# A change to a kernel

A Trainium2 kernel in raw Bass. Each change is traced through the code before it is run; then its result is given, and at the end why.

## The inputs

From the reference program:

~~~python
kernel_name = 'mk_recurrent_d1_jaxref_r8_e8dd9a'
~~~

The reference program's inputs, by name, type and shape:

~~~text
L0_attn_x: float32 [2, 2048, 128]
L0_attn_time_decay: float32 [16, 1]
L0_attn_time_first: float32 [16, 1]
L0_attn_time_mix: float32 [1, 1, 128]
L0_attn_Wk: float32 [128, 128]
L0_attn_Wv: float32 [128, 128]
L0_attn_Wr: float32 [128, 128]
L0_attn_Wo: float32 [128, 128]
L0_ffn_Wg: float32 [128, 8]
L0_ffn_bg: float32 [8]
L0_ffn_W1: float32 [8, 128, 512]
L0_ffn_b1: float32 [8, 512]
L0_ffn_W2: float32 [8, 512, 128]
L0_ffn_b2: float32 [8, 128]
~~~

## The kernel

This version passes the check below.

~~~python
from contextlib import ExitStack
import concourse.bass as bass
from concourse import mybir
F32 = mybir.dt.float32
BF16 = mybir.dt.bfloat16
F16 = mybir.dt.float16
I32 = mybir.dt.int32
ALU = mybir.AluOpType
ACT = mybir.ActivationFunctionType
AX = mybir.AxisListType
P = 128
BATCH, T = 2, 2048
TOK = BATCH * T
NT = TOK // P
BLK = 512
TPB = BLK // P
NB = TOK // BLK
NBB = NB // BATCH
HEADS = 16
HEAD = P // HEADS
E = 8
HID = 512
HC = HID // P
RING = 4
NS = -(-(NT + E - 1) // RING) * RING
TURNS = NS // RING
SPARE = NS * P
STAT = 6
LN_EPS = 1e-5
K_EPS = 1e-16
K_CLAMP = 60.0
TAYLOR = 9
SMALL_DECAY = 0.5
BR = 3 * E
class Steps:
    def __init__(self, eng, sem):
        self.eng, self.sem, self.n = eng, sem, 0
    def link(self, ins):
        ins.then_inc(self.sem, 1)
        self.n = self.n + 1
        self.eng.wait_ge(self.sem, self.n)
def mixture_kernel(nc, x, time_decay, time_first, time_mix, Wk, Wv, Wr, Wo, Wg, bg, W1, b1, W2, b2, out):
    ctx = ExitStack()
    with ctx:
        def sb(name, shape, dt=F32):
            return ctx.enter_context(nc.sbuf_tensor(name, shape, dt))
        def bank(name):
            return ctx.enter_context(nc.psum_tensor(name, [P, BLK], F32))
        def sem(name):
            return ctx.enter_context(nc.semaphore(name))
        xn_rows = nc.dram_tensor("xn_rows", [TOK, P], F32).ap()
        g_rows = nc.dram_tensor("g_rows", [TOK + SPARE, P], F32).ap()
        x_sb = sb("x_sb", [P, NT, P])
        xn_sb = sb("xn_sb", [P, NT, P])
        s_sb = xn_sb
        xnT = sb("xnT", [P, BATCH, T + 1])
        xmT = sb("xmT", [P, TOK])
        kT = sb("kT", [P, TOK])
        vT = sb("vT", [P, TOK])
        rT = sb("rT", [P, TOK])
        g_sb = kT[:, :].rearrange("p (n d) -> p n d", d=P)
        w1 = sb("w1", [P, E, HID])
        w2 = sb("w2", [P, E * HC, P])
        wnat = sb("wnat", [P, 4, P])
        wT = sb("wT", [P, 4, P])
        wg = sb("wg", [P, E])
        bgb = sb("bgb", [P, E])
        bias_nat = sb("bias_nat", [P, (E * HID + E * P) // P])
        bias_r = sb("bias_r", [P, 2, (E * HID + E * P) // P])
        bias_part = sb("bias_part", [P, 3, (E * HID + E * P) // P], BF16)
        bias_mat = sb("bias_mat", [BR, HID + P], BF16)
        tmix = sb("tmix", [P, 1])
        omt = sb("omt", [P, 1])
        tdec = sb("tdec", [P, 1])
        tfir = sb("tfir", [P, 1])
        dec = sb("dec", [P, 1])
        small = sb("small", [P, 1])
        large = sb("large", [P, 1])
        ydec = sb("ydec", [P, 1])
        minus_over_n = sb("minus_over_n", [P, TAYLOR])
        ytab = sb("ytab", [P, TAYLOR])
        ser = sb("ser", [P, 1])
        a_exp = sb("a_exp", [P, 1])
        a = sb("a", [P, 1])
        ef = sb("ef", [P, 1])
        ident = sb("ident", [P, P])
        upper = sb("upper", [P, P], BF16)
        ones = sb("ones", [P, P], BF16)
        keep = sb("keep", [P, NB])
        stats = sb("stats", [P, NT, STAT])
        msum = sb("msum", [P, NT])
        mdif = sb("mdif", [P, NT])
        var = sb("var", [P, NT])
        std = sb("std", [P, NT])
        rstd = sb("rstd", [P, NT])
        newt = sb("newt", [P, NT])
        nbias = sb("nbias", [P, NT])
        logit = sb("logit", [P, NT, E])
        lmax = sb("lmax", [P, NT])
        first = sb("first", [P, E])
        wsel = sb("wsel", [P, NT, E])
        wmax = sb("wmax", [P, NT])
        oh = sb("oh", [P, E, NT], BF16)
        going = sb("going", [P, E, NT])
        tot = sb("tot", [P, E, NT])
        incl = sb("incl", [P, E, NT])
        excl = sb("excl", [P, E, NT])
        cnt_i = sb("cnt_i", [P, 2, E], I32)
        tiles_f = sb("tiles_f", [P, E])
        one8 = sb("one8", [P, E])
        end_t = sb("end_t", [P, E])
        base_s = sb("base_s", [P, E])
        posw = sb("posw", [P, E, NT])
        pos = sb("pos", [P, NT])
        pos_i = sb("pos_i", [P, 3, NT], I32)
        hi_f = sb("hi_f", [P, NT])
        lo_f = sb("lo_f", [P, NT])
        iota_s = sb("iota_s", [P, NS])
        padrow = sb("padrow", [P, NS])
        iota_h = sb("iota_h", [P, P], F16)
        tokc = sb("tokc", [P, NT])
        ohlo = sb("ohlo", [P, NT, P], F16)
        ohhi = sb("ohhi", [P, 2, NT, NS], F16)
        inv = sb("inv", [P, 2, NS])
        gidx_f = sb("gidx_f", [P, NS])
        pad_f = sb("pad_f", [P, 2, NS])
        gidx = sb("gidx", [P, NS], I32)
        sidx = sb("sidx", [P, NS], I32)
        ecmp = sb("ecmp", [P, NS, E])
        esum = sb("esum", [P, NS])
        etab = sb("etab", [P, NS], I32)
        row_i = sb("row_i", [BR, 2], I32)
        row_e = sb("row_e", [BR, 1])
        sel = sb("sel", [BR, NS], BF16)
        gi = sb("gi", [P, RING], I32)
        si = sb("si", [P, RING], I32)
        xg = [sb(f"xg{j}", [P, P]) for j in range(RING)]
        xgT = [sb(f"xgT{j}", [P, P]) for j in range(2)]
        sel_t = [sb(f"sel_t{j}", [BR, P], BF16) for j in range(RING)]
        w1e = [sb(f"w1e{j}", [P, HID]) for j in range(2)]
        w2e = [sb(f"w2e{j}", [P, HID]) for j in range(2)]
        sgm = [sb(f"sgm{j}", [P, P]) for j in range(2)]
        gout = [sb(f"gout{j}", [P, P]) for j in range(RING)]
        zk = sb("zk", [P, BLK + 1])
        zkv = sb("zkv", [P, BLK + 1])
        ohhi_f = ohhi[:, :, :, :].rearrange("p a n s -> p (a n s)").bitcast(F32)
        hidT = [ohhi_f[:, m * HID:(m + 1) * HID] for m in range(2)]
        rw = sb("rw", [P, BLK])
        ohlo_f = ohlo[:, :, :].rearrange("p n s -> p (n s)").bitcast(F32)
        den, rden, num, signum = (ohlo_f[:, m * BLK:(m + 1) * BLK] for m in range(4))
        psX, psH0, psH1, psT0, psT1, psY, psS, psG = [bank(f"ps{i}") for i in range(8)]
        psH, psT = [psH0, psH1], [psT0, psT1]
        psXg, psYe = [psX, psT0], [psY, psT1]
        ld_x = [sem("ld_x0"), sem("ld_x1")]
        ld_proj = sem("ld_proj")
        ld_small = sem("ld_small")
        ld_w1 = sem("ld_w1")
        ld_w2 = sem("ld_w2")
        bias_rows_in = sem("bias_rows_in")
        consts = sem("consts")
        pool_step = sem("pool_step")
        dve_step = sem("dve_step")
        act_step = sem("act_step")
        bias_split = sem("bias_split")
        dec_ready = sem("dec_ready")
        omt_ready = sem("omt_ready")
        wT_ps = sem("wT_ps")
        wT_ready = sem("wT_ready")
        var_ready = sem("var_ready")
        std_ready = sem("std_ready")
        ln_ready = sem("ln_ready")
        xn_pool = sem("xn_pool")
        xn_dve = sem("xn_dve")
        xn_stored = sem("xn_stored")
        xnT_ps = sem("xnT_ps")
        xnT_ready = sem("xnT_ready")
        mixed_a = sem("mixed_a")
        xm_ready = sem("xm_ready")
        gates = sem("gates")
        oh_ready = sem("oh_ready")
        prefix_ready = sem("prefix_ready")
        onehots = sem("onehots")
        inv_ps = sem("inv_ps")
        idx_ready = sem("idx_ready")
        experts_ready = sem("experts_ready")
        kvr_ps = [sem("k_ps"), sem("v_ps"), sem("r_ps")]
        kvr_out = [sem("k_out"), sem("v_out"), sem("r_out")]
        gidx_staged = sem("gidx_staged")
        sidx_staged = sem("sidx_staged")
        gathered = [sem(f"gathered{j}") for j in range(RING)]
        scattered = [sem(f"scattered{j}") for j in range(RING)]
        xgT_ps = sem("xgT_ps")
        layer1_in = sem("layer1_in")
        hid_ps = sem("hid_ps")
        hid_ready = sem("hid_ready")
        w2e_ready = sem("w2e_ready")
        y_ps = sem("y_ps")
        sgm_ready = sem("sgm_ready")
        g_ready = sem("g_ready")
        sig_ready = sem("sig_ready")
        k_capped = sem("k_capped")
        k_ready = sem("k_ready")
        den_ready = sem("den_ready")
        den_eps = sem("den_eps")
        rw_ready = sem("rw_ready")
        s_ps = sem("s_ps")
        s_ready = sem("s_ready")
        g_loaded = [sem("g_loaded0"), sem("g_loaded1")]
        prod_ready = sem("prod_ready")
        out_pool = sem("out_pool")
        out_dve = sem("out_dve")
        stored = sem("stored")
        NCONST = 15
        x_v = x.rearrange("b (n p) d -> p (b n) d", p=P)
        out_v = out.rearrange("b (n p) d -> p (b n) d", p=P)
        xn_v = xn_rows.rearrange("(n p) d -> p n d", p=P)
        g_v = g_rows[0:TOK, :].rearrange("(n p) d -> p n d", p=P)
        HALF = NT // 2
        block = ctx.enter_context(nc.Block())
        @block.sync
        def _(sp):
            for b in range(BATCH):
                sp.dma_start(x_sb[:, b * HALF:(b + 1) * HALF, :],
                             x_v[:, b * HALF:(b + 1) * HALF, :]).then_inc(ld_x[b], 16)
            sp.wait_ge(ld_small, 16 * 7)
            sp.wait_ge(ld_proj, 16 * 4)
            sp.dma_start(w1[:, :, :], W1.rearrange("e d h -> d e h")).then_inc(ld_w1, 16)
            sp.dma_start(w2[:, :, :], W2.rearrange("e (c p) d -> p (e c) d", p=P)).then_inc(ld_w2, 16)
            sp.wait_ge(bias_split, 1)
            n1 = E * HID // P
            for j in range(3):
                rows = bias_mat[j * E:(j + 1) * E, :]
                sp.dma_start(rows[:, 0:HID].rearrange("e (p c) -> e p c", c=n1),
                             bias_part[:, j, 0:n1]).then_inc(bias_rows_in, 16)
                sp.dma_start(rows[:, HID:].rearrange("e (p c) -> e p c", c=E),
                             bias_part[:, j, n1:]).then_inc(bias_rows_in, 16)
            for b in range(BATCH):
                sp.wait_ge(xn_pool, NBB * (b + 1))
                sp.wait_ge(xn_dve, NBB * (b + 1))
                sp.dma_start(xn_v[:, b * HALF:(b + 1) * HALF, :],
                             xn_sb[:, b * HALF:(b + 1) * HALF, :]).then_inc(xn_stored, 16)
            for j in range(RING):
                sp.wait_ge(scattered[j], 16 * TURNS)
            sp.wait_ge(rw_ready, NB)
            for b in range(BATCH):
                sp.dma_start(g_sb[:, b * HALF:(b + 1) * HALF, :],
                             g_v[:, b * HALF:(b + 1) * HALF, :]).then_inc(g_loaded[b], 16)
            for c in range(NB):
                if c % 2:
                    sp.wait_ge(out_pool, c // 2 + 1)
                else:
                    sp.wait_ge(out_dve, c // 2 + 1)
                sp.dma_start(out_v[:, c * TPB:(c + 1) * TPB, :],
                             g_sb[:, c * TPB:(c + 1) * TPB, :]).then_inc(stored, 16)
            sp.wait_ge(stored, 16 * NB)
        @block.gpsimd
        def _(pool):
            g = nc.gpsimd
            step = Steps(pool, pool_step)
            step.link(g.memset(ident[:, :], 0.0))
            g.affine_select(out=ident[:, :], in_=ident[:, :], compare_op=ALU.not_equal, fill=1.0, base=0,
                            pattern=[[-1, P]], channel_multiplier=1).then_inc(consts, 1)
            step.link(g.memset(upper[:, :], 1.0))
            g.affine_select(out=upper[:, :], in_=upper[:, :], compare_op=ALU.is_gt, fill=0.0, base=0,
                            pattern=[[1, P]], channel_multiplier=-1).then_inc(consts, 1)
            g.memset(ones[:, :], 1.0).then_inc(consts, 1)
            step.link(g.memset(keep[:, :], 1.0))
            g.memset(keep[:, :].rearrange("p (b k) -> p b k", b=BATCH)[:, :, 0], 0.0).then_inc(consts, 1)
            step.link(g.memset(going[:, :, :], 1.0))
            g.memset(going[:, :, 0], 0.0).then_inc(consts, 1)
            g.memset(one8[:, :], 1.0).then_inc(consts, 1)
            g.memset(xnT[:, :, 0], 0.0).then_inc(consts, 1)
            for n in range(1, TAYLOR + 1):
                last = g.memset(minus_over_n[:, n - 1:n], -1.0 / n)
            last.then_inc(consts, 1)
            g.iota(first[:, :], pattern=[[-1, E]], base=E, channel_multiplier=0,
                   allow_small_or_imprecise_dtypes=True).then_inc(consts, 1)
            g.iota(iota_h[:, :], pattern=[[1, P]], base=0, channel_multiplier=0,
                   allow_small_or_imprecise_dtypes=True).then_inc(consts, 1)
            g.iota(iota_s[:, :], pattern=[[1, NS]], base=0, channel_multiplier=0,
                   allow_small_or_imprecise_dtypes=True).then_inc(consts, 1)
            g.iota(tokc[:, :], pattern=[[P, NT]], base=-TOK // 2, channel_multiplier=1,
                   allow_small_or_imprecise_dtypes=True).then_inc(consts, 1)
            g.iota(padrow[:, :], pattern=[[P, NS]], base=TOK, channel_multiplier=1,
                   allow_small_or_imprecise_dtypes=True).then_inc(consts, 1)
            g.iota(row_i[:, 0:1], pattern=[[0, 1]], base=0, channel_multiplier=1).then_inc(consts, 1)
            g.memset(zk[:, :], 0.0)
            g.memset(zkv[:, :], 0.0).then_inc(consts, 1)
            pool.wait_ge(ln_ready, 1)
            for k in range(NB):
                for j in range(2):
                    n = k * TPB + j
                    last = g.tensor_scalar(xn_sb[:, n, :], x_sb[:, n, :], rstd[:, n:n + 1], nbias[:, n:n + 1],
                                           ALU.mult, ALU.add)
                last.then_inc(xn_pool, 1)
            def gather(s_i, j, count=None):
                g.tensor_copy(gi[:, j:j + 1], gidx[:, bass.ds(s_i * RING + j, 1)]).then_inc(gidx_staged, 1)
                pool.wait_ge(xn_stored, 16 * BATCH)
                pool.wait_ge(gidx_staged, count)
                g.indirect_dma_start(xg[j][:, :], None, xn_rows,
                                     bass.IndirectOffsetOnAxis(gi[:, j:j + 1], 0)).then_inc(gathered[j], 16)
            def scatter(s_i, j):
                count = s_i * RING + (j + 1)
                pool.wait_ge(g_ready, count)
                g.tensor_copy(si[:, j:j + 1], sidx[:, bass.ds(s_i * RING + j, 1)]).then_inc(sidx_staged, 1)
                pool.wait_ge(idx_ready, 1)
                pool.wait_ge(sidx_staged, count)
                g.indirect_dma_start(g_rows, bass.IndirectOffsetOnAxis(si[:, j:j + 1], 0), gout[j][:, :],
                                     None).then_inc(scattered[j], 16)
            pool.wait_ge(idx_ready, 1)
            pool.wait_ge(xn_stored, 16 * BATCH)
            g.tensor_copy(gi[:, :], gidx[:, 0:RING]).then_inc(pool_step, 1)
            pool.wait_ge(pool_step, step.n + 1)
            for j in range(RING):
                g.indirect_dma_start(xg[j][:, :], None, xn_rows,
                                     bass.IndirectOffsetOnAxis(gi[:, j:j + 1], 0)).then_inc(gathered[j], 16)
            def turn(i, first=False, last=False):
                for j in range(RING):
                    if not last:
                        pool.wait_ge(xgT_ps, i * RING + (j + 1))
                        gather(i + 1, j, count=i * RING + (j + 1))
                    if j >= 2:
                        scatter(i, j - 2)
                    elif not first:
                        scatter(i - 1, j + 2)
            turn(0, first=True)
            with pool.Fori(1, TURNS - 1) as i:
                turn(i)
            turn(TURNS - 1, last=True)
            for j in range(2, RING):
                scatter(TURNS - 1, j)
            for c in range(1, NB, 2):
                pool.wait_ge(prod_ready, c + 1)
                g.tensor_tensor(g_sb[:, c * TPB:(c + 1) * TPB, :], g_sb[:, c * TPB:(c + 1) * TPB, :],
                                x_sb[:, c * TPB:(c + 1) * TPB, :], ALU.add).then_inc(out_pool, 1)
        @block.vector
        def _(dve):
            v = nc.vector
            step = Steps(dve, dve_step)
            for b in range(BATCH):
                dve.wait_ge(ld_x[b], 16)
                for n in range(b * HALF, (b + 1) * HALF):
                    last = v.bn_stats(stats[:, n, :], x_sb[:, n, :])
            step.link(last)
            dve.wait_ge(ld_small, 16 * 7)
            dve.wait_ge(consts, NCONST)
            v.tensor_scalar(omt[:, :], tmix[:, :], -1.0, 1.0, ALU.mult, ALU.add).then_inc(omt_ready, 1)
            step.link(v.tensor_copy(bias_part[:, 0, :], bias_nat[:, :]))
            step.link(v.tensor_tensor(bias_r[:, 0, :], bias_nat[:, :], bias_part[:, 0, :], ALU.subtract))
            step.link(v.tensor_copy(bias_part[:, 1, :], bias_r[:, 0, :]))
            step.link(v.tensor_tensor(bias_r[:, 1, :], bias_r[:, 0, :], bias_part[:, 1, :], ALU.subtract))
            v.tensor_copy(bias_part[:, 2, :], bias_r[:, 1, :]).then_inc(bias_split, 1)
            dve.wait_ge(dec_ready, 1)
            step.link(v.tensor_scalar(ydec[:, :], dec[:, :], SMALL_DECAY, None, ALU.min))
            v.tensor_scalar(small[:, :], dec[:, :], SMALL_DECAY, None, ALU.is_le)
            step.link(v.tensor_scalar(ytab[:, :], minus_over_n[:, :], ydec[:, 0:1], None, ALU.mult))
            v.tensor_scalar(large[:, :], small[:, :], -1.0, 1.0, ALU.mult, ALU.add)
            step.link(v.tensor_scalar(ser[:, :], ytab[:, TAYLOR - 1:TAYLOR], 1.0, None, ALU.add))
            for n in range(TAYLOR - 1, 0, -1):
                step.link(v.tensor_scalar(ser[:, :], ser[:, :], ytab[:, n - 1:n], 1.0, ALU.mult, ALU.add))
            step.link(v.tensor_tensor(ser[:, :], ser[:, :], small[:, :], ALU.mult))
            step.link(v.scalar_tensor_tensor(out=a[:, :], in0=a_exp[:, :], scalar=large[:, 0:1],
                                             in1=ser[:, :], op0=ALU.mult, op1=ALU.add))
            v.tensor_tensor(msum[:, :], stats[:, :, 1], stats[:, :, 4], ALU.add)
            step.link(v.tensor_tensor(mdif[:, :], stats[:, :, 1], stats[:, :, 4], ALU.subtract))
            v.tensor_tensor(var[:, :], stats[:, :, 2], stats[:, :, 5], ALU.add)
            step.link(v.scalar_tensor_tensor(out=newt[:, :], in0=mdif[:, :], scalar=0.25, in1=mdif[:, :],
                                             op0=ALU.mult, op1=ALU.mult))
            step.link(v.scalar_tensor_tensor(out=var[:, :], in0=var[:, :], scalar=1.0 / P, in1=newt[:, :],
                                             op0=ALU.mult, op1=ALU.add))
            ins = v.tensor_scalar(var[:, :], var[:, :], LN_EPS, None, ALU.add)
            ins.then_inc(var_ready, 1)
            dve.wait_ge(var_ready, 1)
            dve.wait_ge(std_ready, 1)
            step.link(v.reciprocal(rstd[:, :], std[:, :]))
            step.link(v.tensor_tensor(newt[:, :], rstd[:, :], rstd[:, :], ALU.mult))
            step.link(v.tensor_tensor(newt[:, :], newt[:, :], var[:, :], ALU.mult))
            step.link(v.tensor_scalar(newt[:, :], newt[:, :], -0.5, 1.5, ALU.mult, ALU.add))
            step.link(v.tensor_tensor(rstd[:, :], rstd[:, :], newt[:, :], ALU.mult))
            ins = v.scalar_tensor_tensor(out=nbias[:, :], in0=msum[:, :], scalar=-0.5, in1=rstd[:, :],
                                         op0=ALU.mult, op1=ALU.mult)
            ins.then_inc(ln_ready, 1)
            dve.wait_ge(ln_ready, 1)
            def mix_shifted(k):
                dve.wait_ge(mixed_a, k + 1)
                b, c = divmod(k, NBB)
                if c:
                    dve.wait_ge(xnT_ready, k + 1)
                v.scalar_tensor_tensor(out=xmT[:, k * BLK:(k + 1) * BLK], in0=xnT[:, b, c * BLK:(c + 1) * BLK],
                                       scalar=omt[:, 0:1], in1=xmT[:, k * BLK:(k + 1) * BLK],
                                       op0=ALU.mult, op1=ALU.add).then_inc(xm_ready, 1)
            for k in range(NB):
                for j in range(2, TPB):
                    n = k * TPB + j
                    last = v.tensor_scalar(xn_sb[:, n, :], x_sb[:, n, :], rstd[:, n:n + 1], nbias[:, n:n + 1],
                                           ALU.mult, ALU.add)
                last.then_inc(xn_dve, 1)
                if k >= 2:
                    if k == 2:
                        dve.wait_ge(omt_ready, 1)
                    mix_shifted(k - 2)
            mix_shifted(NB - 2)
            mix_shifted(NB - 1)
            dve.wait_ge(gates, NB)
            gate_ps = psG[:, 0:NT * E].rearrange("p (n e) -> p n e", e=E)
            step.link(v.tensor_tensor(logit[:, :, :], gate_ps, bgb[:, :].unsqueeze(1).to_broadcast([P, NT, E]),
                                      ALU.add))
            step.link(v.tensor_reduce(lmax[:, :], logit[:, :, :], AX.X, ALU.max))
            step.link(v.tensor_tensor(wsel[:, :, :], logit[:, :, :],
                                      lmax[:, :].unsqueeze(2).to_broadcast([P, NT, E]), ALU.is_equal))
            step.link(v.tensor_tensor(wsel[:, :, :], wsel[:, :, :],
                                      first[:, :].unsqueeze(1).to_broadcast([P, NT, E]), ALU.mult))
            step.link(v.tensor_reduce(wmax[:, :], wsel[:, :, :], AX.X, ALU.max))
            ins = v.tensor_tensor(oh[:, :, :].rearrange("p e n -> p n e"), wsel[:, :, :],
                                  wmax[:, :].unsqueeze(2).to_broadcast([P, NT, E]), ALU.is_equal)
            ins.then_inc(oh_ready, 1)
            dve.wait_ge(oh_ready, 1)
            dve.wait_ge(prefix_ready, 1)
            EN = E * NT
            flat = lambda t: t[:, :, :].rearrange("p e n -> p (e n)")
            step.link(v.tensor_copy(flat(tot), psS[:, EN:2 * EN]))
            step.link(v.tensor_tensor_scan(flat(incl), flat(going), flat(tot), 0.0, ALU.mult, ALU.add))
            v.tensor_tensor(flat(excl), flat(incl), flat(tot), ALU.subtract)
            step.link(v.tensor_scalar(cnt_i[:, 0, :], incl[:, :, NT - 1], float(P - 1), None, ALU.add))
            step.link(v.tensor_scalar(cnt_i[:, 1, :], cnt_i[:, 0, :], 7, None, ALU.logical_shift_right))
            step.link(v.tensor_copy(tiles_f[:, :], cnt_i[:, 1, :]))
            step.link(v.tensor_tensor_scan(end_t[:, :], one8[:, :], tiles_f[:, :], 0.0, ALU.mult, ALU.add))
            step.link(v.tensor_tensor(base_s[:, :], end_t[:, :], tiles_f[:, :], ALU.subtract))
            step.link(v.tensor_scalar(base_s[:, :], base_s[:, :], float(P), None, ALU.mult))
            step.link(v.tensor_tensor(flat(posw), psS[:, 0:EN], flat(excl), ALU.add))
            step.link(v.tensor_tensor(posw[:, :, :], posw[:, :, :],
                                      base_s[:, :].unsqueeze(2).to_broadcast([P, E, NT]), ALU.add))
            step.link(v.tensor_tensor(posw[:, :, :], posw[:, :, :], oh[:, :, :], ALU.mult))
            step.link(v.tensor_reduce(pos[:, :], posw[:, :, :].rearrange("p e n -> p n e"), AX.X, ALU.add))
            step.link(v.tensor_copy(pos_i[:, 0, :], pos[:, :]))
            v.tensor_scalar(pos_i[:, 1, :], pos_i[:, 0, :], 7, None, ALU.logical_shift_right)
            step.link(v.tensor_scalar(pos_i[:, 2, :], pos_i[:, 0, :], P - 1, None, ALU.bitwise_and))
            v.tensor_copy(hi_f[:, :], pos_i[:, 1, :])
            step.link(v.tensor_copy(lo_f[:, :], pos_i[:, 2, :]))
            step.link(v.tensor_tensor(ohhi[:, 1, :, :], iota_s[:, :].unsqueeze(1).to_broadcast([P, NT, NS]),
                                      hi_f[:, :].unsqueeze(2).to_broadcast([P, NT, NS]), ALU.is_equal))
            v.tensor_tensor(ohhi[:, 0, :, :], ohhi[:, 1, :, :],
                            tokc[:, :].unsqueeze(2).to_broadcast([P, NT, NS]), ALU.mult)
            for n in range(NT):
                last = v.tensor_scalar(ohlo[:, n, :], iota_h[:, :], lo_f[:, n:n + 1], None, ALU.is_equal)
            last.then_inc(onehots, 1)
            step.link(v.tensor_tensor(ecmp[:, :, :], iota_s[:, :].unsqueeze(2).to_broadcast([P, NS, E]),
                                      end_t[:, :].unsqueeze(1).to_broadcast([P, NS, E]), ALU.is_ge))
            step.link(v.tensor_reduce(esum[:, :], ecmp[:, :, :], AX.X, ALU.add))
            step.link(v.tensor_scalar(row_i[:, 1:2], row_i[:, 0:1], E - 1, None, ALU.bitwise_and))
            step.link(v.tensor_copy(row_e[:, :], row_i[:, 1:2]))
            v.tensor_scalar(sel[:, :], esum[0:BR, :], float(E - 1), row_e[:, 0:1], ALU.min, ALU.is_equal)
            v.tensor_scalar(etab[:, :], esum[:, :], float(E - 1), None, ALU.min).then_inc(experts_ready, 1)
            def cap_keys(b):
                dve.wait_ge(kvr_out[0], NBB * (b + 1))
                v.tensor_scalar(kT[:, b * T:(b + 1) * T], kT[:, b * T:(b + 1) * T], K_CLAMP, None,
                                ALU.min).then_inc(k_capped, 1)
            cap_keys(0)
            dve.wait_ge(inv_ps, 1)
            step.link(v.tensor_copy(inv[:, :, :].rearrange("p a s -> p (a s)"), psG[:, 0:2 * NS]))
            step.link(v.scalar_tensor_tensor(out=gidx_f[:, :], in0=inv[:, 1, :], scalar=float(TOK // 2),
                                             in1=inv[:, 0, :], op0=ALU.mult, op1=ALU.add))
            v.tensor_copy(gidx[:, :], gidx_f[:, :])
            step.link(v.tensor_tensor(pad_f[:, 0, :], inv[:, 1, :], padrow[:, :], ALU.mult))
            step.link(v.tensor_tensor(pad_f[:, 1, :], padrow[:, :], pad_f[:, 0, :], ALU.subtract))
            v.tensor_tensor(sidx[:, :], pad_f[:, 1, :], gidx_f[:, :], ALU.add).then_inc(idx_ready, 1)
            cap_keys(1)
            def gate_rows(i, j, reused):
                dve.wait_ge(sgm_ready, i * RING + (j + 1))
                if reused:
                    dve.wait_ge(scattered[j], i * 16)
                v.tensor_tensor(gout[j][:, :], psYe[j % 2][:, 0:P], sgm[j % 2][:, :],
                                ALU.mult).then_inc(g_ready, 1)
            def copy_w2(i, j):
                e = dve.value_load(etab[0:1, bass.ds(i * RING + j, 1)], min_val=0, max_val=E - 1)
                v.tensor_copy(w2e[j % 2][:, :], w2[:, bass.ds(e * HC, HC), :].rearrange("p c d -> p (c d)")
                              ).then_inc(w2e_ready, 1)
            def attend(i, part_no):
                q = i - 1
                here = bass.ds(q * BLK, BLK)
                step.n = step0 + q * LOOP_STEPS + done[0]
                if part_no == 0:
                    v.tensor_scalar(zkv[:, 0:1], zkv[:, BLK:BLK + 1], keep[:, bass.ds(q, 1)], None, ALU.mult)
                    v.tensor_scalar(zk[:, 0:1], zk[:, BLK:BLK + 1], keep[:, bass.ds(q, 1)], None, ALU.mult)
                    step.link(v.tensor_tensor(vT[:, here], kT[:, here], vT[:, here], ALU.mult))
                    step.link(v.tensor_tensor_scan(zk[:, 1:BLK + 1], a[:, 0:1].to_broadcast([P, BLK]),
                                                   kT[:, here], zk[:, 0:1], ALU.mult, ALU.add))
                    v.scalar_tensor_tensor(out=den[:, :], in0=kT[:, here], scalar=ef[:, 0:1],
                                           in1=zk[:, 0:BLK], op0=ALU.mult, op1=ALU.add).then_inc(den_ready, 1)
                    done[0] += 2
                elif part_no == 1:
                    step.link(v.tensor_tensor_scan(zkv[:, 1:BLK + 1], a[:, 0:1].to_broadcast([P, BLK]),
                                                   vT[:, here], zkv[:, 0:1], ALU.mult, ALU.add))
                    step.link(v.scalar_tensor_tensor(out=num[:, :], in0=vT[:, here], scalar=ef[:, 0:1],
                                                     in1=zkv[:, 0:BLK], op0=ALU.mult, op1=ALU.add))
                    dve.wait_ge(sig_ready, i)
                    v.tensor_tensor(signum[:, :], num[:, :], rT[:, here], ALU.mult)
                    done[0] += 2
                else:
                    half = slice((part_no - 2) * BLK // 2, (part_no - 1) * BLK // 2)
                    if part_no == 2:
                        dve.wait_ge(den_eps, i)
                    step.link(v.reciprocal(rden[:, half], den[:, half]))
                    if part_no == 2 and not isinstance(i, int):
                        dve.wait_ge(s_ps, i - 1)
                    last = v.tensor_tensor(rw[:, half], signum[:, half], rden[:, half], ALU.mult)
                    if part_no == 3:
                        last.then_inc(rw_ready, 1)
                    done[0] += 1
            LOOP_STEPS = 6
            done = [0]
            step0 = step.n
            def turn(i, first=False, last=False, attends=False):
                done[0] = 0
                for j in range(RING):
                    if attends:
                        attend(i, j)
                    if j:
                        gate_rows(i, j - 1, reused=not first)
                    elif not first:
                        gate_rows(i - 1, RING - 1, reused=not isinstance(i, int) or i > 1)
                    if j < RING - 1:
                        copy_w2(i, j + 1)
                    elif not last:
                        copy_w2(i + 1, 0)
            dve.wait_ge(ld_w2, 16)
            copy_w2(0, 0)
            turn(0, first=True)
            dve.wait_ge(k_ready, BATCH)
            dve.wait_ge(kvr_out[1], NB)
            turn(1, attends=True)
            with dve.Fori(2, TURNS - 1) as i:
                turn(i, attends=True)
            turn(TURNS - 1, last=True)
            gate_rows(TURNS - 1, RING - 1, reused=True)
            dve.wait_ge(s_ready, NB)
            for c in range(NB):
                if c % NBB == 0:
                    dve.wait_ge(g_loaded[c // NBB], 16)
                cols = slice(c * TPB, (c + 1) * TPB)
                v.tensor_tensor(g_sb[:, cols, :], g_sb[:, cols, :], s_sb[:, cols, :],
                                ALU.mult).then_inc(prod_ready, 1)
                if c % 2 == 0:
                    dve.wait_ge(prod_ready, c + 1)
                    v.tensor_tensor(g_sb[:, cols, :], g_sb[:, cols, :], x_sb[:, cols, :],
                                    ALU.add).then_inc(out_dve, 1)
        @block.scalar
        def _(act):
            s = nc.scalar
            act.dma_start(tmix[:, :], time_mix.rearrange("a b d -> d (a b)")).then_inc(ld_small, 16)
            act.dma_start(bgb[:, :], bg.rearrange("(o e) -> o e", o=1).to_broadcast([P, E])).then_inc(ld_small, 16)
            act.dma_start(wg[:, :], Wg).then_inc(ld_small, 16)
            act.dma_start(bias_nat[:, 0:E * HID // P],
                          b1.rearrange("e h -> (e h)").rearrange("(p c) -> p c", p=P)).then_inc(ld_small, 16)
            act.dma_start(bias_nat[:, E * HID // P:],
                          b2.rearrange("e h -> (e h)").rearrange("(p c) -> p c", p=P)).then_inc(ld_small, 16)
            act.dma_start(tdec[:, :], time_decay.to_broadcast([HEADS, HEAD])).then_inc(ld_small, 16)
            act.dma_start(tfir[:, :], time_first.to_broadcast([HEADS, HEAD])).then_inc(ld_small, 16)
            for t, w in enumerate((Wk, Wv, Wr, Wo)):
                act.dma_start(wnat[:, t, :], w).then_inc(ld_proj, 16)
            act.wait_ge(ld_small, 16 * 7)
            s.activation(dec[:, :], tdec[:, :], ACT.Exp).then_inc(act_step, 1)
            s.activation(ef[:, :], tfir[:, :], ACT.Exp)
            act.wait_ge(act_step, 1)
            s.activation(a_exp[:, :], dec[:, :], ACT.Exp, scale=-1.0).then_inc(dec_ready, 1)
            act.wait_ge(wT_ps, 1)
            s.copy(wT[:, :, :].rearrange("p t d -> p (t d)"), psX[:, :]).then_inc(wT_ready, 1)
            act.wait_ge(var_ready, 1)
            s.activation(std[:, :], var[:, :], ACT.Sqrt).then_inc(std_ready, 1)
            for k in range(NB):
                b, c = divmod(k, NBB)
                act.wait_ge(xnT_ps, k + 1)
                s.copy(xnT[:, b, 1 + c * BLK:1 + (c + 1) * BLK], psT[k % 2][:, :]).then_inc(xnT_ready, 1)
                s.mul(xmT[:, k * BLK:(k + 1) * BLK], psT[k % 2][:, :], tmix[:, 0:1]).then_inc(mixed_a, 1)
            def kvr(k):
                here = bass.ds(k * BLK, BLK)
                for t, (dst, ps) in enumerate(((kT, psH0), (vT, psH1), (rT, psY))):
                    act.wait_ge(kvr_ps[t], k + 1)
                    s.copy(dst[:, here], ps[:, :]).then_inc(kvr_out[t], 1)
            with act.Fori(0, NB) as k:
                kvr(k)
            def exp_k(b):
                act.wait_ge(k_capped, b + 1)
                s.activation(kT[:, b * T:(b + 1) * T], kT[:, b * T:(b + 1) * T], ACT.Exp).then_inc(k_ready, 1)
            def layer1_inputs(i, j):
                e = act.value_load(etab[0:1, bass.ds(i * RING + j, 1)], min_val=0, max_val=E - 1)
                s.copy(w1e[j % 2][:, :], w1[:, bass.ds(e, 1), :].rearrange("p o h -> p (o h)"))
                s.copy(sel_t[j][:, :], sel[:, bass.ds(i * RING + j, 1)].to_broadcast([BR, P]))
                act.wait_ge(xgT_ps, i * RING + (j + 1))
                s.copy(xgT[j % 2][:, :], psXg[j % 2][:, 0:P]).then_inc(layer1_in, 1)
            def relu(i, j):
                act.wait_ge(hid_ps, i * RING + (j + 1))
                s.activation(hidT[j % 2][:, :], psH[j % 2][:, :], ACT.Relu).then_inc(hid_ready, 1)
            def sigmoid_y(i, j):
                act.wait_ge(y_ps, i * RING + (j + 1))
                if not isinstance(i, int) or i * RING + j >= 2:
                    act.wait_ge(g_ready, i * RING + (j - 1))
                s.activation(sgm[j % 2][:, :], psYe[j % 2][:, 0:P], ACT.Sigmoid).then_inc(sgm_ready, 1)
            def copy_s(i):
                act.wait_ge(s_ps, i - 1)
                s.copy(s_sb[:, bass.ds((i - 2) * TPB, TPB), :], psS[:, :].rearrange("p (n d) -> p n d", d=P)
                       ).then_inc(s_ready, 1)
            def turn(i, first=False, last=False, attends=False, projects=False):
                for j in range(RING):
                    if j < RING - 1:
                        layer1_inputs(i, j + 1)
                    elif not last:
                        layer1_inputs(i + 1, 0)
                    relu(i, j)
                    if attends and j == 0:
                        here = bass.ds((i - 1) * BLK, BLK)
                        s.activation(rT[:, here], rT[:, here], ACT.Sigmoid).then_inc(sig_ready, 1)
                    if attends and j == 1:
                        act.wait_ge(den_ready, i)
                        s.activation(den[:, :], den[:, :], ACT.Copy, bias=K_EPS).then_inc(den_eps, 1)
                    if projects and j == 2:
                        copy_s(i)
                    if j:
                        sigmoid_y(i, j - 1)
                    elif not first:
                        sigmoid_y(i - 1, RING - 1)
            act.wait_ge(experts_ready, 1)
            act.wait_ge(ld_w1, 16)
            exp_k(0)
            act.wait_ge(inv_ps, 1)
            layer1_inputs(0, 0)
            exp_k(1)
            turn(0, first=True)
            act.wait_ge(kvr_out[2], NB)
            act.wait_ge(xn_stored, 16 * BATCH)
            turn(1, attends=True)
            with act.Fori(2, TURNS - 1) as i:
                turn(i, attends=True, projects=True)
            turn(TURNS - 1, last=True, projects=True)
            sigmoid_y(TURNS - 1, RING - 1)
        @block.tensor
        def _(pe):
            t = nc.tensor
            pe.wait_ge(consts, NCONST)
            pe.wait_ge(ld_proj, 16 * 4)
            for m in range(4):
                last = t.transpose(psX[:, m * P:(m + 1) * P], wnat[:, m, :], ident[:, :])
            last.then_inc(wT_ps, 1)
            def logits(k):
                b, c = divmod(k, NBB)
                pe.wait_ge(xnT_ready, k + 1)
                for j in range(TPB):
                    n = k * TPB + j
                    c0 = 1 + c * BLK + j * P
                    last = t.matmul(psG[:, n * E:(n + 1) * E], xnT[:, b, c0:c0 + P], wg[:, :],
                                    start=True, stop=True)
                last.then_inc(gates, 1)
            for k in range(NB):
                pe.wait_ge(xn_pool, k + 1)
                pe.wait_ge(xn_dve, k + 1)
                if k >= 2:
                    pe.wait_ge(mixed_a, k - 1)
                for j in range(TPB):
                    last = t.transpose(psT[k % 2][:, j * P:(j + 1) * P], xn_sb[:, k * TPB + j, :], ident[:, :])
                last.then_inc(xnT_ps, 1)
                if k == 1:
                    pe.wait_ge(ld_small, 16 * 7)
                if k:
                    logits(k - 1)
            logits(NB - 1)
            pe.wait_ge(wT_ready, 1)
            def kvr(k, first=False):
                pe.wait_ge(xm_ready, k + 1)
                for m, ps in enumerate((psH0, psH1, psY)):
                    if not first:
                        pe.wait_ge(kvr_out[m], k)
                    t.matmul(ps[:, :], wT[:, m, :], xmT[:, bass.ds(k * BLK, BLK)],
                             start=True, stop=True).then_inc(kvr_ps[m], 1)
            def prefix():
                pe.wait_ge(oh_ready, 1)
                EN = E * NT
                ohf = oh[:, :, :].rearrange("p e n -> p (e n)")
                t.matmul(psS[:, 0:EN], upper[:, :], ohf, start=True, stop=True)
                t.matmul(psS[:, EN:2 * EN], ones[:, :], ohf, start=True, stop=True).then_inc(prefix_ready, 1)
            kvr(0, first=True)
            prefix()
            with pe.Fori(1, NB - 2) as k:
                kvr(k)
            pe.wait_ge(onehots, 1)
            for n in range(NT):
                last = t.matmul(psG[:, 0:2 * NS].rearrange("p (a s) -> p a s", a=2), ohlo[:, n, :],
                                ohhi[:, :, n, :], start=(n == 0), stop=(n == NT - 1))
            last.then_inc(inv_ps, 1)
            for k in range(NB - 2, NB):
                kvr(k)
            def transpose_rows(i, j):
                pe.wait_ge(gathered[j], (i + 1) * 16)
                t.transpose(psXg[j % 2][:, 0:P], xg[j][:, :], ident[:, :]).then_inc(xgT_ps, 1)
            def layer1(i, j):
                pe.wait_ge(layer1_in, i * RING + (j + 1))
                for c in range(HC):
                    cols = slice(c * P, (c + 1) * P)
                    t.matmul(psH[j % 2][:, cols], w1e[j % 2][:, cols], xgT[j % 2][:, :], start=True, stop=False)
                    last = t.matmul(psH[j % 2][:, cols], bias_mat[:, cols], sel_t[j][:, :],
                                    start=False, stop=True)
                last.then_inc(hid_ps, 1)
            def layer2(i, j):
                pe.wait_ge(w2e_ready, i * RING + (j + 1))
                pe.wait_ge(hid_ready, i * RING + (j + 1))
                for c in range(HC):
                    cols = slice(c * P, (c + 1) * P)
                    t.matmul(psYe[j % 2][:, 0:P], hidT[j % 2][:, cols], w2e[j % 2][:, cols],
                             start=(c == 0), stop=False)
                t.matmul(psYe[j % 2][:, 0:P], sel_t[j][:, :], bias_mat[:, HID:],
                         start=False, stop=True).then_inc(y_ps, 1)
            def project(i):
                pe.wait_ge(rw_ready, i - 1)
                if not isinstance(i, int) or i > 2:
                    pe.wait_ge(s_ready, i - 2)
                for j in range(TPB):
                    last = t.matmul(psS[:, j * P:(j + 1) * P], rw[:, j * P:(j + 1) * P], wT[:, 3, :],
                                    start=True, stop=True)
                last.then_inc(s_ps, 1)
            def turn(i, first=False, last=False, projects=False):
                for j in range(RING):
                    if j < RING - 1:
                        transpose_rows(i, j + 1)
                    elif not last:
                        transpose_rows(i + 1, 0)
                    layer1(i, j)
                    if j:
                        layer2(i, j - 1)
                    elif not first:
                        layer2(i - 1, RING - 1)
                    if projects and j == 1:
                        project(i)
            pe.wait_ge(bias_rows_in, 16 * 6)
            for m in range(3):
                pe.wait_ge(kvr_out[m], NB)
            transpose_rows(0, 0)
            turn(0, first=True)
            turn(1)
            turn(2, projects=True)
            with pe.Fori(3, TURNS - 1) as i:
                turn(i, projects=True)
            turn(TURNS - 1, last=True, projects=True)
            layer2(TURNS - 1, RING - 1)
_INS = ['L0_attn_x', 'L0_attn_time_decay', 'L0_attn_time_first', 'L0_attn_time_mix', 'L0_attn_Wk', 'L0_attn_Wv',
        'L0_attn_Wr', 'L0_attn_Wo', 'L0_ffn_Wg', 'L0_ffn_bg', 'L0_ffn_W1', 'L0_ffn_b1', 'L0_ffn_W2', 'L0_ffn_b2']
def kernel(**inputs):
    import numpy as _np
    import concourse.bacc as _bacc
    from concourse import mybir as _mybir
    from concourse.bass_utils import run_bass_kernel_spmd as _run
    nc = _bacc.Bacc("TRN2", target_bir_lowering=False, num_devices=1)
    arrays, args = {}, []
    for name in _INS:
        arr = _np.ascontiguousarray(inputs[name])
        arrays[f"in_{name}"] = arr
        args.append(nc.dram_tensor(f"in_{name}", arr.shape, _mybir.dt.from_np(arr.dtype), kind="ExternalInput").ap())
    args.append(nc.dram_tensor("out_x", (BATCH, T, P), F32, kind="ExternalOutput").ap())
    mixture_kernel(nc, *args)
    r = _run(nc, [arrays], core_ids=[0])
    return r.results[0]["out_x"]
~~~

## The check

Each version is built for the chip and then run in the instruction-level simulator with its race detector on. The run must end, and the outputs must be finite and agree with the reference within bounds. A version can fail by a data race, a semaphore race, a deadlock, NaN or inf, wrong values, a read of memory that it has not written, or a refusal by the build. The simulator fills memory that was never written with NaN and refuses most reads of bytes that still belong to an earlier tile. The race detector takes semaphore waits and drains, with what follows from them, as order. Queue order serves between TensorE's matmuls and transposes, except in the row-tile case below; on another engine it does not order a compute instruction's write after an earlier compute instruction's read, whatever the distance. It also counts as data races, when nothing orders them, two engines on one PSUM bank and 32-partition quadrant, reads included; two matmuls from different row tiles of one tiling mode into one bank and quadrant; and two Pool instructions in which different Q7 cores both read or both write the same 16 partitions, the cores being counted from each operand's start partition. A wait on an engine's compute instruction covers its earlier compute instructions. Most reads of SBUF or PSUM bytes last written under another tensor's name are refused, padding included.

## Change 1, to the kernel above

~~~diff
--- before.py
+++ after.py
@@ -193,7 +193,7 @@
         layer1_in = sem("layer1_in")
         hid_ps = sem("hid_ps")
         hid_ready = sem("hid_ready")
-        w2e_ready = sem("w2e_ready")
+        sel_ready = sem("sel_ready")
         y_ps = sem("y_ps")
         sgm_ready = sem("sgm_ready")
         g_ready = sem("g_ready")
@@ -293,18 +293,28 @@
                     last = g.tensor_scalar(xn_sb[:, n, :], x_sb[:, n, :], rstd[:, n:n + 1], nbias[:, n:n + 1],
                                            ALU.mult, ALU.add)
                 last.then_inc(xn_pool, 1)
-            def gather(s_i, j, count=None):
-                g.tensor_copy(gi[:, j:j + 1], gidx[:, bass.ds(s_i * RING + j, 1)]).then_inc(gidx_staged, 1)
+            def counted(count):
+                return count if isinstance(count, int) else pool.compute_val(count)
+            def stage_gather(i, j):
+                pool.wait_ge(xgT_ps, i * RING + (j + 2))
+                g.tensor_copy(gi[:, j:j + 2], gidx[:, bass.ds((i + 1) * RING + j, 2)]).then_inc(gidx_staged, 1)
+            def gather(i, j):
+                staged = counted(i * 2 + (j // 2 + 1))
                 pool.wait_ge(xn_stored, 16 * BATCH)
-                pool.wait_ge(gidx_staged, count)
+                pool.wait_ge(gidx_staged, staged)
                 g.indirect_dma_start(xg[j][:, :], None, xn_rows,
                                      bass.IndirectOffsetOnAxis(gi[:, j:j + 1], 0)).then_inc(gathered[j], 16)
-            def scatter(s_i, j):
-                count = s_i * RING + (j + 1)
-                pool.wait_ge(g_ready, count)
-                g.tensor_copy(si[:, j:j + 1], sidx[:, bass.ds(s_i * RING + j, 1)]).then_inc(sidx_staged, 1)
+            def stage_scatter(i, j):
+                if not isinstance(i, int) or i:
+                    pool.wait_ge(scattered[j], i * 16)
+                    pool.wait_ge(scattered[j + 1], i * 16)
+                g.tensor_copy(si[:, j:j + 2], sidx[:, bass.ds(i * RING + j, 2)]).then_inc(sidx_staged, 1)
+            def scatter(i, j):
+                gated = counted(i * RING + (j + 1))
+                staged = counted(i * 2 + (j // 2 + 1))
                 pool.wait_ge(idx_ready, 1)
-                pool.wait_ge(sidx_staged, count)
+                pool.wait_ge(g_ready, gated)
+                pool.wait_ge(sidx_staged, staged)
                 g.indirect_dma_start(g_rows, bass.IndirectOffsetOnAxis(si[:, j:j + 1], 0), gout[j][:, :],
                                      None).then_inc(scattered[j], 16)
             pool.wait_ge(idx_ready, 1)
@@ -316,17 +326,25 @@
                                      bass.IndirectOffsetOnAxis(gi[:, j:j + 1], 0)).then_inc(gathered[j], 16)
             def turn(i, first=False, last=False):
                 for j in range(RING):
+                    if j % 2 == 0:
+                        if not last:
+                            stage_gather(i, j)
+                        if j == 2:
+                            stage_scatter(i, 0)
+                        elif not first:
+                            stage_scatter(i - 1, 2)
                     if not last:
-                        pool.wait_ge(xgT_ps, i * RING + (j + 1))
-                        gather(i + 1, j, count=i * RING + (j + 1))
+                        gather(i, j)
                     if j >= 2:
                         scatter(i, j - 2)
                     elif not first:
                         scatter(i - 1, j + 2)
             turn(0, first=True)
-            with pool.Fori(1, TURNS - 1) as i:
+            turn(1)
+            with pool.Fori(2, TURNS - 1) as i:
                 turn(i)
             turn(TURNS - 1, last=True)
+            stage_scatter(TURNS - 1, 2)
             for j in range(2, RING):
                 scatter(TURNS - 1, j)
             for c in range(1, NB, 2):
@@ -471,10 +489,8 @@
                     dve.wait_ge(scattered[j], i * 16)
                 v.tensor_tensor(gout[j][:, :], psYe[j % 2][:, 0:P], sgm[j % 2][:, :],
                                 ALU.mult).then_inc(g_ready, 1)
-            def copy_w2(i, j):
-                e = dve.value_load(etab[0:1, bass.ds(i * RING + j, 1)], min_val=0, max_val=E - 1)
-                v.tensor_copy(w2e[j % 2][:, :], w2[:, bass.ds(e * HC, HC), :].rearrange("p c d -> p (c d)")
-                              ).then_inc(w2e_ready, 1)
+            def select_expert(i, j):
+                return v.tensor_copy(sel_t[j][:, :], sel[:, bass.ds(i * RING + j, 1)].to_broadcast([BR, P]))
             def attend(i, part_no):
                 q = i - 1
                 here = bass.ds(q * BLK, BLK)
@@ -515,16 +531,18 @@
                 for j in range(RING):
                     if attends:
                         attend(i, j)
+                    if j < RING - 2:
+                        if not first or j:
+                            select_expert(i, j + 2)
+                    elif not last:
+                        select_expert(i + 1, j - 2)
                     if j:
                         gate_rows(i, j - 1, reused=not first)
                     elif not first:
                         gate_rows(i - 1, RING - 1, reused=not isinstance(i, int) or i > 1)
-                    if j < RING - 1:
-                        copy_w2(i, j + 1)
-                    elif not last:
-                        copy_w2(i + 1, 0)
-            dve.wait_ge(ld_w2, 16)
-            copy_w2(0, 0)
+            select_expert(0, 0)
+            select_expert(0, 1)
+            select_expert(0, 2).then_inc(sel_ready, 1)
             turn(0, first=True)
             dve.wait_ge(k_ready, BATCH)
             dve.wait_ge(kvr_out[1], NB)
@@ -582,12 +600,17 @@
             def exp_k(b):
                 act.wait_ge(k_capped, b + 1)
                 s.activation(kT[:, b * T:(b + 1) * T], kT[:, b * T:(b + 1) * T], ACT.Exp).then_inc(k_ready, 1)
-            def layer1_inputs(i, j):
-                e = act.value_load(etab[0:1, bass.ds(i * RING + j, 1)], min_val=0, max_val=E - 1)
+            def expert(i, j):
+                return act.value_load(etab[0:1, bass.ds(i * RING + j, 1)], min_val=0, max_val=E - 1)
+            def copy_w1(i, j):
+                e = expert(i, j)
                 s.copy(w1e[j % 2][:, :], w1[:, bass.ds(e, 1), :].rearrange("p o h -> p (o h)"))
-                s.copy(sel_t[j][:, :], sel[:, bass.ds(i * RING + j, 1)].to_broadcast([BR, P]))
+            def copy_xgT(i, j):
                 act.wait_ge(xgT_ps, i * RING + (j + 1))
                 s.copy(xgT[j % 2][:, :], psXg[j % 2][:, 0:P]).then_inc(layer1_in, 1)
+            def copy_w2(i, j):
+                e = expert(i, j)
+                s.copy(w2e[j % 2][:, :], w2[:, bass.ds(e * HC, HC), :].rearrange("p c d -> p (c d)"))
             def relu(i, j):
                 act.wait_ge(hid_ps, i * RING + (j + 1))
                 s.activation(hidT[j % 2][:, :], psH[j % 2][:, :], ACT.Relu).then_inc(hid_ready, 1)
@@ -603,10 +626,14 @@
             def turn(i, first=False, last=False, attends=False, projects=False):
                 for j in range(RING):
                     if j < RING - 1:
-                        layer1_inputs(i, j + 1)
+                        copy_xgT(i, j + 1)
                     elif not last:
-                        layer1_inputs(i + 1, 0)
+                        copy_xgT(i + 1, 0)
                     relu(i, j)
+                    if j < RING - 2:
+                        copy_w1(i, j + 2)
+                    elif not last:
+                        copy_w1(i + 1, j - 2)
                     if attends and j == 0:
                         here = bass.ds((i - 1) * BLK, BLK)
                         s.activation(rT[:, here], rT[:, here], ACT.Sigmoid).then_inc(sig_ready, 1)
@@ -619,11 +646,19 @@
                         sigmoid_y(i, j - 1)
                     elif not first:
                         sigmoid_y(i - 1, RING - 1)
+                    if j < RING - 1:
+                        copy_w2(i, j + 1)
+                    elif not last:
+                        copy_w2(i + 1, 0)
             act.wait_ge(experts_ready, 1)
             act.wait_ge(ld_w1, 16)
             exp_k(0)
             act.wait_ge(inv_ps, 1)
-            layer1_inputs(0, 0)
+            copy_w1(0, 0)
+            copy_xgT(0, 0)
+            copy_w1(0, 1)
+            act.wait_ge(ld_w2, 16)
+            copy_w2(0, 0)
             exp_k(1)
             turn(0, first=True)
             act.wait_ge(kvr_out[2], NB)
@@ -692,15 +727,18 @@
                 pe.wait_ge(gathered[j], (i + 1) * 16)
                 t.transpose(psXg[j % 2][:, 0:P], xg[j][:, :], ident[:, :]).then_inc(xgT_ps, 1)
             def layer1(i, j):
+                if isinstance(i, int) and i * RING + j < 3:
+                    pe.wait_ge(sel_ready, 1)
+                else:
+                    pe.wait_ge(g_ready, i * RING + (j - 2) if j >= 2 else (i - 1) * RING + (j + 2))
                 pe.wait_ge(layer1_in, i * RING + (j + 1))
                 for c in range(HC):
                     cols = slice(c * P, (c + 1) * P)
-                    t.matmul(psH[j % 2][:, cols], w1e[j % 2][:, cols], xgT[j % 2][:, :], start=True, stop=False)
-                    last = t.matmul(psH[j % 2][:, cols], bias_mat[:, cols], sel_t[j][:, :],
+                    t.matmul(psH[j % 2][:, cols], bias_mat[:, cols], sel_t[j][:, :], start=True, stop=False)
+                    last = t.matmul(psH[j % 2][:, cols], w1e[j % 2][:, cols], xgT[j % 2][:, :],
                                     start=False, stop=True)
                 last.then_inc(hid_ps, 1)
             def layer2(i, j):
-                pe.wait_ge(w2e_ready, i * RING + (j + 1))
                 pe.wait_ge(hid_ready, i * RING + (j + 1))
                 for c in range(HC):
                     cols = slice(c * P, (c + 1) * P)
~~~

### Trace

1. The diff, in order.
 - Semaphores: `w2e_ready` becomes `sel_ready`.
 - Pool: index staging becomes pairwise (`gi[:, j:j+2]`, `si[:, j:j+2]`; `gidx_staged`, `sidx_staged` at two per turn). `counted`, `stage_gather` and `stage_scatter` are new, turn 1 is unrolled, and a last `stage_scatter(TURNS - 1, 2)` is added.
 - DVE: `copy_w2` goes, with its wait on `ld_w2`. `select_expert` writes `sel_t[j]`.
 - ACT: `layer1_inputs` splits into `copy_w1` and `copy_xgT`, and `copy_w2` arrives. The `sel_t` copy leaves ACT.
 - PE: `layer1` gains `sel_ready`/`g_ready` waits, and the bias matmul goes first. `layer2` loses its `w2e_ready` wait.
 - Sizes: NT=32, NS=40, TURNS=10. A tile is numbered n=4i+j, 0 to 39.

2. Pool gathers. `stage_gather(i, j)` waits `xgT_ps >= 4i+j+2`.
 - Turn 0, j=0 waits for 2, so tiles 0 and 1 are transposed. Those transposes waited on `gathered[0]` and `gathered[1]`, so the DMAs that read `gi[:, 0:2]` have finished and xg0, xg1 are free.
 - Counts: stages raise `gidx_staged` to 1, 2, then 3, 4. `gather` waits `2i + j//2 + 1`: turn 0 gives 1,1,2,2, turn 5 gives 11,11,12,12. These match.
 - Columns for turn 8 end at 39, inside NS=40.

3. Pool scatters. Can `si[:, 0:2]` be rewritten under a DMA still reading it?
 - `stage_scatter(i, 0)` waits `scattered[0]` and `scattered[1]` at 16i. By then scatters for turns 0..i-1 have been issued on each slot, so the count is exact.
 - `stage_scatter(0, 2)` runs in the unrolled `turn(1)` with an int 0 and needs no wait. In the Fori, i-1 is symbolic, so the wait is emitted.
 - The final call waits 144 on slots 2 and 3, whose ninth scatters were issued in turn 9's j=0 and j=1.
 - `scatter` keeps `g_ready >= n+1` before the DMA, so gout is ready. `idx_ready` was waited before any read of `sidx`.

4. `sel_t` reuse on DVE. In the iteration for tile m, `select_expert` writes tile m+2's slot, before `gate_rows` of tile m-1.
 - The slot's old content is tile m-2, last read by `layer2(m-2)`. DVE ran `gate_rows(m-2)` one iteration earlier, after `sgm_ready >= m-1`, which follows `y_ps` of that tile. The overwrite is ordered.
 - Reading `sel` itself: it was written before the `step.link` calls after `inv_ps`, and those waits cover the write.

5. `sel_t` consumption on PE. For n >= 3, `layer1(n)` waits `g_ready >= n-2`: for j>=2 `i * RING + (j - 2)`, otherwise `(i - 1) * RING + (j + 2)`, the same number.
 - `g_ready` = n-2 is the increment of `gate_rows(n-3)`, which follows `select_expert` of tile n in the same DVE iteration.
 - Tile 3: selected in turn 0 j=1, wait value 1. Tile 4: selected at j=2, wait value 2. Tiles 0 to 2 use `sel_ready`, whose single increment is on the third copy. All are covered.

6. ACT buffers.
 - `copy_w1(m+2)` overwrites what `layer1(m)` read, after `relu(m)` waited `hid_ps >= m+1`. The later `layer1_in` increment from `copy_xgT(m+2)` covers it for PE.
 - `copy_w2(m+1)` overwrites what `layer2(m-1)` read, after `sigmoid_y(m-1)` waited `y_ps >= m`. `hid_ready` of tile m+1 comes later on ACT and covers it. `ld_w2` is now waited on ACT before tile 0.
 - hidT, psH and xgT keep their ordering through `hid_ps`, `y_ps` and `layer1_in`.

7. Order of the layer 1 matmuls. The first matmul of each column group now has `start=True` with the bias, and the second adds. The Trainium skill's PSUM page says the clear covers a whole bank but changes no data, and each group is finished before the next opens, so earlier columns survive. Operands are unchanged.

8. Waits removed with `copy_w2` on DVE. The old `pe.wait_ge(w2e_ready, n+1)` covered more than w2e. DVE issued `copy_w2(n)` after `gate_rows(n-2)`, so it also told PE that DVE had finished reading `psYe[n % 2]`. What orders that now?
 - `layer2(n)` runs in PE iteration n+1, after `layer1(n+1)`, which waits `g_ready >= n-1`, the increment of `gate_rows(n-2)`.
 - n=2: `layer1(3)` waits 1, so tile 0's read of psY is done. n=20: `layer1(21)` waits 19, covering tile 18. n=38: `layer1(39)` waits 9*4+1 = 37, covering tile 36.

9. n=39, `layer2(TURNS - 1, RING - 1)` after the last turn. No `layer1(40)` precedes it. It writes `psYe[1]` = psT1, columns 0 to 127. The previous user of that bank is tile 37, read by `gate_rows(9, 1)` on DVE, whose increment makes `g_ready` 38. PE has only waited for 37.

10. Can another chain supply 38?
 - `layer2(39)` waits `hid_ready >= 40`, from `relu(39)`. ACT before `relu(39)`: `copy_xgT(39)`, `relu(38)`, `copy_s`, `sigmoid_y(37)` with `g_ready >= 36`, `copy_w2(39)`. The next one, `sigmoid_y(38)`, waits only 37 and comes after `relu(39)`.
 - `copy_s(9)` waits `s_ps >= 8`, from PE's `project(9)`, which waits `rw_ready >= 8`, from DVE in turn 8.
 - PE's last `layer1_in` (40) comes from ACT in iteration 38, and `gathered[3]` at 160 is Pool's gather in turn 8, earlier still.
 - ACT's own read of psT1 in `sigmoid_y(37)` is covered by `hid_ready`. DVE's read is not.
 - From the other side, `gate_rows(37)` waits `sgm_ready >= 38` and `scattered[1] >= 144`, neither of which holds PE back.
 So the DVE read of psT1 for tile 37 and the TensorE write for tile 39 are unordered.

11. Deadlock. `layer1(m)` needs `gate_rows(m-3)`, whose `layer2(m-3)` sits at PE iteration m-2. ACT's sigmoid of that tile is at iteration m-2, after `relu(m-2)`. Pool's new waits ask for transposes already due and scatters already issued. No cycle appears. `compute_val` is a builder call whose body is not printed, and nothing is concluded from it.

12. Weighing. The one fault is the tail write of psT1: same bytes, same bank and quadrants, two engines, no wait between. Timing may often leave DVE finished first, but the detector counts only waits and drains, with what follows from them. The forecast is a data race in the last tile, on PSUM.

Verdict before the run: it fails with a data race (chance of passing: 6 in 100).

### Result

The version failed with a data race.

~~~text
PsumBankConflict: PSUM bank conflict (core 0): PE WRITE(ps4) and the earlier DVE READ(ps4) both use PSUM bank 4, partitions 0-31, and nothing orders them: the earlier instruction is DVE instruction #335 and engine PE is only synchronized with DVE instructions through #334.
Prior Instruction I-837 : DVE TensorTensor wait:S[scattered1]>=144 out=[dt.float32@gout1_set:[[128, 128], [1, 128]]] in=[dt.float32@ps4_set:[[512, 128], [1, 128]], dt.float32@sgm1_set:[[128, 128], [1, 128]]] op=AluOpType.mult  update:S[g_ready]++1
Current Instruction I-2270 :  PE Matmult wait:S[hid_ready]>=40 out=[dt.float32@ps4_set:[[512, 128], [1, 128]]] in=[dt.float32@w2e1_set:[[512, 128], [1, 128]], dt.float32@ohhi_set+512:[[1280, 128], [1, 128]]] start_tensor_calc=True stop_tensor_calc=False tile_size=(128, 128) tile_position=(0, 0) 
~~~

## Trying a fix

Steps 9 and 10 found this fault. PE's matmul waiting `hid_ready` at 40 writes ps4, which is `psT1`, for tile 39. DVE instruction #335, waiting `scattered1` at 144, reads it for tile 37. PE is synchronized only through #334; the repair must supply `g_ready` at 38.

~~~diff
--- before.py
+++ after.py
@@ -778,4 +778,5 @@
                 turn(i, projects=True)
             turn(TURNS - 1, last=True, projects=True)
+            pe.wait_ge(g_ready, TURNS * RING - 2)
             layer2(TURNS - 1, RING - 1)
 _INS = ['L0_attn_x', 'L0_attn_time_decay', 'L0_attn_time_first', 'L0_attn_time_mix', 'L0_attn_Wk', 'L0_attn_Wv',
~~~

`TURNS * RING - 2` is 38, the increment of `gate_rows(9, 1)`, so DVE's read of tile 37 precedes the last `layer2`. Earlier tiles have the wait in `layer1(n+1)`. No cycle arises: that gate needs `y_ps` of tile 37, already issued by PE, and a scatter of turn 8. Later `g_ready` increments come from DVE after the counted ones. What remains is a hidden fault in the Pool staging or the output tail. Chance of passing: 90 in 100.

The patched version passed the check.

The run confirms that a `g_ready` wait at 38 orders the last PE write after DVE's read, and that the Pool staging and output tail hide no further fault the check can see; it was not run on a chip. The patch cures the fault. All of the change stays; PE only gives up starting the last `layer2` before DVE has finished tile 37, an overlap that was unsafe.

## Why change 1 failed

The deciding rule is the check's: only waits and drains, with what follows from them, order two engines on one PSUM bank and quadrant. Before the change `pe.wait_ge(w2e_ready, i * RING + (j + 1))` protected these lines, since DVE issued `copy_w2` of a tile after `gate_rows` two tiles back. The Trainium skill's PSUM page says that overlapping accesses raise `PSUM_COLLISION` and a colliding reader mostly gets wrong data.

The trace in hindsight. The forecast of a data race was right. Steps 8 to 10 decided it, and they hold: step 8 listed what the removed wait also covered, step 9 found the tile without a following `layer1`, and step 10 searched for another chain.

Step 4 stands when recounted: `sel_t` has RING = 4 slots, so slot (m+2) % 4 last held tile m-2.

Step 11 left `compute_val` open; the patched version keeps it and passes.

To carry over. When a copy moves to another engine and its semaphore wait is removed, list every earlier instruction of the old engine that the wait also covered, and check the replacement wait for the last tile outside the loop, where no following iteration supplies it.
